# A change to a kernel

A Trainium2 kernel in raw Bass for eight cores. Each change is traced through the code before it is run; then its result is given, and at the end why.

## The inputs

From the reference program:

~~~python
kernel_name = 'mk_sandwich_d2_jaxref_1024_3e81e3'
~~~

The reference program's inputs, by name, type and shape, before any split over the cores:

~~~text
L0_attn_x: float32 [8, 4096, 1024]
L0_attn_gamma: float32 [1024]
L0_attn_w_qkv: float32 [3072, 1024]
L0_attn_w_out: float32 [1024, 1024]
L0_ffn_rhs: float32 [1024, 1024]
L1_attn_gamma: float32 [1024]
L1_attn_w_qkv: float32 [3072, 1024]
L1_attn_w_out: float32 [1024, 1024]
L1_ffn_qweights: int32 [6, 1024, 1024]
L1_ffn_scales: float32 [6, 1024, 64]
L1_ffn_biases: float32 [6, 1024]
L1_ffn_lora_a: float32 [6, 32, 1024]
L1_ffn_lora_b: float32 [6, 1024, 32]
L1_ffn_ln_gamma: float32 [3, 1024]
L1_ffn_ln_beta: float32 [3, 1024]
~~~

## The kernel

This version passes the check below. Parts that the changes do not touch are left out, as marked.

~~~python
import numpy as np
import ml_dtypes
import concourse.bass as bass
import concourse.mybir as mybir
from concourse.bass_utils import run_bass_kernel_spmd
F32 = mybir.dt.float32
BF16 = mybir.dt.bfloat16
I32 = mybir.dt.int32
AF = mybir.ActivationFunctionType
ALU = mybir.AluOpType
AX = mybir.AxisListType
BF = ml_dtypes.bfloat16
SEQ = 4096
D = 1024
NT = SEQ // 128
NQ = SEQ // 512
H = 8
DH = 128
NF = D // 128
SCALE_ATTN = float(DH) ** -0.5
C1 = float(np.sqrt(128.0))
MAGIC = 12582912.0
EPI_PART = 4
def _nop(e):
    return e.engine_nop() if hasattr(e, "engine_nop") else e.nop()
class Prog:
    ENGINES = ("sync", "vector", "scalar", "tensor", "gpsimd")
# ... lines 28 to 57 left out
    def sem(self, name):
        if name not in self.sems:
            self.sems[name] = self.nc.alloc_semaphore(name)
            self.counts[name] = 0
        return name
    def c(self, name):
        return self.counts.get(name, 0)
    def add(self, eng, fn, waits=(), inc=None, dma=False, chain=True):
        amt = 16 if dma else 1
        incs = inc if isinstance(inc, (list, tuple)) else ([inc] if inc else [])
        out = []
        for s in incs:
            self.sem(s)
            self.counts[s] += amt
            out.append((s, amt))
        ws = [(s, v) for (s, v) in waits if s is not None and v > 0]
        for s, _ in ws:
            self.sem(s)
        self.steps.append((eng, fn, ws, out[:1], dma, chain))
        for extra in out[1:]:
            self.steps.append((eng, _nop, [], [extra], False, True))
        return self.counts[incs[0]] if incs else 0
    def barrier(self):
        ws = [(s, self.c(s)) for s in self.counts if self.c(s) > 0]
        for eng in self.ENGINES:
            self.add(eng, _nop, waits=ws)
    def emit(self):
        steps = self.steps
        with self.nc.Block() as block:
            for eng_name in self.ENGINES:
                def mk(name):
                    def f(eng):
                        hw = {}
                        own = {}
                        for (e, fn, waits, incs, dma, chain) in steps:
                            if e != name:
                                continue
                            pend = []
                            if name != "tensor" and chain:
                                for (s, v) in own.items():
                                    if v > hw.get(s, 0):
                                        pend.append((s, v))
                                        hw[s] = v
                            for (s, v) in waits:
                                if v > hw.get(s, 0):
                                    pend.append((s, v))
                                    hw[s] = v
                            for (s, v) in pend[:-1]:
                                eng.wait_ge(self.sems[s], v)
                            inst = fn(eng)
                            if pend:
                                s, v = pend[-1]
                                inst._wait_ge(self.sems[s], v)
                            for (s, a) in incs:
                                inst.then_inc(self.sems[s], a)
                                if not dma:
                                    own[s] = own.get(s, 0) + a
                    return f
                getattr(block, eng_name)(mk(eng_name))
class Mem:
    def __init__(self, nc):
# ... lines 119 to 121 left out
        A = self._at
# ... lines 123 to 189 left out
        self.ps2 = [nc.alloc_psum_tensor(f"pp{i}", [128, 1024], F32) for i in range(4)]
# ... lines 191 to 193 left out
    def _at(self, name, shape, dtype, alias=None, sub=0):
        esize = {F32: 4, BF16: 2, I32: 4}[dtype]
        nbytes = int(np.prod(shape[1:])) * esize
        if alias is not None:
            off = self._offsets[alias] + sub
        else:
            off = self.off
            self.off += (nbytes + 31) & ~31
        t = self.nc.alloc_sbuf_tensor_at(name, shape, dtype, offset=off)
        self._offsets[name] = off
        return t
def col(M, i):
    return M.cols[:, i:i + 1]
def col2(M, i):
    return M.cols2[:, i:i + 1]
def emit_consts(p, M, io):
    nc = p.nc
    idb = nc.inline_tensor(np.eye(128, dtype=BF), "identb_c")
    p.add("sync", lambda e: e.dma_start(out=M.ident_bf[:], in_=idb.ap()),
          inc="dc", dma=True)
    p.add("vector", lambda e: e.memset(M.ones_col[:], 1.0), inc="vc")
    p.add("vector", lambda e: e.memset(M.onesK1[:], 1.0), inc="vc")
    p.add("vector", lambda e: e.memset(M.ones128[:], 1.0), inc="vc")
    p.add("vector", lambda e: e.memset(M.epscol[:], 1e-5), inc="vc")
    p.add("vector", lambda e: e.memset(M.eps11[:], 1e-5), inc="vc")
    for key, dst in (("gcols", M.gcol), ("lgcols", M.lgcol), ("lbcols", M.lbcol),
                     ("bcols", M.bcol)):
        if key in io:
            p.add("sync", lambda e, ap=io[key], dst=dst: e.dma_start(out=dst[:], in_=ap),
                  inc="dc", dma=True)
    p.dc = p.c("dc")
    p.vc = p.c("vc")
def engine_queues(p):
    def PE(fn, *waits, inc=False):
        p.add("tensor", fn, waits=[w for w in waits if w], inc="mm" if inc else None)
        return ("mm", p.c("mm"))
    def DV(fn, *waits):
        return ("ve", p.add("vector", fn, waits=[w for w in waits if w], inc="ve"))
    def AC(fn, *waits):
        return ("ae", p.add("scalar", fn, waits=[w for w in waits if w], inc="ae", chain=False))
    def GP(fn, *waits):
        return ("ge", p.add("gpsimd", fn, waits=[w for w in waits if w], inc="ge"))
    def DMA(out, in_, sem, *waits):
        v = p.add("sync", lambda e: e.dma_start(out=out, in_=in_),
                  waits=[w for w in waits if w], inc=sem, dma=True, chain=False)
        return (sem, v)
    return PE, DV, AC, GP, DMA
def rsqrt_eps(DV, var, y, vh, t, *waits):
    DV(lambda e: e.tensor_scalar(vh, var, 1e-5, -0.5, ALU.add, ALU.mult), *waits)
    DV(lambda e: e.tensor_scalar(y.bitcast(I32), vh.bitcast(I32), -0.5, 519526879.0,
                                 ALU.mult, ALU.add))
    for _ in range(3):
        DV(lambda e: e.scalar_tensor_tensor(t, y, y, vh, ALU.mult, ALU.mult))
        tok = DV(lambda e: e.tensor_scalar(y, t, 1.5, y, ALU.add, ALU.mult))
    return tok
def quantise_rhs(p, M, S, io, free):
    rhsT, rhs, rrow, rq = io["rhsT"], io["rhs"], io["rrow"], io["rq"]
    PE, DV, AC, GP, DMA = engine_queues(p)
    rb_free = None
    for o in range(NF):
        d = DMA(S.rb[:], rhsT[o * 128:(o + 1) * 128, :], "rb", rb_free, *free)
        yield
        rb_free = DV(lambda e, o=o: e.tensor_reduce(S.rmx[:, o:o + 1], S.rb[:], AX.X, ALU.max,
                                                    apply_absolute_value=True), d)
    DV(lambda e: e.tensor_scalar(S.rsc[:], S.rmx[:], 1e-12, 1.0 / 127.0, ALU.max, ALU.mult))
    d = DV(lambda e: e.reciprocal(S.rin[:], S.rsc[:]))
    for k, c in ((0, S.rsc), (1, S.rin)):
        st = ("rr", p.add("sync", lambda e, k=k, c=c: e.dma_start(
            out=rrow[k].rearrange("(o p) -> p o", p=128), in_=c[:], allow_slow_non_contiguous=True),
            waits=[d], inc="rr", dma=True, chain=False))
    yield
    ri_in = DMA(S.ri[:], rrow[1:2, :].broadcast_to([128, D]), "ri", st, *free)
    q_free = rb_free
    for j in range(NF):
# ... lines 268 to 276 left out
def fold_weights(p, M, S, io):
    qwT, scT, laN, lbT, wfold = (io[k] for k in ("qwT", "scT", "laN", "lbT", "wfold"))
    PE, DV, AC, GP, DMA = engine_queues(p)
    LORA = M.ps2[3]
# ... lines 281 to 283 left out
    def load_lora(i):
        lora_in[i] = [DMA(stg[k], src[i].rearrange("r (a b) -> r a b", b=256), f"fl{k}", stg_free)
                      for k, src in ((0, laN), (1, lbT))]
# ... lines 287 to 291 left out
    def load_q(n):
        i, j, s = n // NF, n % NF, n % 2
        q_in[n] = (DMA(S.fqi[:, s, :], qwT[i, j * 128:(j + 1) * 128, :], f"fq{s}", q_free[s]),
                   DMA(S.fsc[:, s, :], scT[i, 8 * j:8 * j + 8, :].unsqueeze(1).broadcast_to([8, 16, D]),
                       f"fs{s}", s_free[s]))
    def dequant(n):
        s = n % 2
        d1, d2 = q_in[n]
        qf = S.fqf[:, s, :]
        a = AC(lambda e: e.activation(qf, S.fqi[:, s, :], AF.Identity, bias=S.neg1[:],
                                      scale=1.0 / 7.5), d1, neg1_ok)
        s_free[s] = mul[n] = GP(lambda e: e.tensor_mul(qf, qf, S.fsc[:, s, :]), a, d2)
    def fold(n):
# ... lines 305 to 314 left out
        for hf in (0, 1):
            t = l_used = PE(lambda e, hf=hf: e.matmul(
                LORA[:, hf * 512:(hf + 1) * 512], S.fla[:, j * 128:(j + 1) * 128],
                S.flb[:, hf * 512:(hf + 1) * 512], start=True, stop=True, skip_group_check=True),
                *((lora_ok, lora_free) if hf == 0 else ()), inc=(hf == 1))
        if i % 2 == 0:
# ... lines 321 to 340 left out
def centre_biases(p, M, S, io, free):
    PE, DV, AC, GP, DMA = engine_queues(p)
    rb_free = None
    for i in range(3):
        d = DMA(S.rb[:], io["brow"][2 * i:2 * i + 1, :].broadcast_to([128, D]), "rb", rb_free, *free)
        yield
        rb_free = DV(lambda e: e.reduce_sum(S.fws[:, 0:1], S.rb[:], axis=AX.X), d)
        DV(lambda e: e.tensor_scalar(S.fws[:, 1:2], S.fws[:, 0:1], 1.0 / D, None, ALU.mult))
        DV(lambda e, i=i: e.tensor_scalar(M.bc[:, i, :], M.bcol[:, 2 * i, :], S.fws[:, 1:2], None,
                                          ALU.subtract), ("dc", p.dc))
class AttnMem:
    def __init__(self, nc, base):
# ... lines 353 to 355 left out
        def put(name, shape, dt, at=None):
            nonlocal off
            size = int(np.prod(shape[1:])) * {F32: 4, BF16: 2, I32: 4}[dt]
            o = off if at is None else at
            t = nc.alloc_sbuf_tensor_at("s_" + name, shape, dt, offset=o)
            if at is None:
                off += (size + 31) & ~31
            assert o + size <= self.end, (name, o + size, self.end)
            self.at[name] = o
            return t, o
# ... lines 366 to 403 left out
        self.q, _ = put("q", [128, 2, 8, 512], BF16, at=oxn)
        self.feat, _ = put("feat", [128, 2, 8, 512], BF16, at=owk)
        self.probs, _ = put("probs", [128, 4, 1024], BF16, at=oq)
        self.rb, _ = put("rb", [128, 1024], F32, at=owv + 8192)
        self.ri, _ = put("ri", [128, 1024], F32, at=owv + 12288)
        self.rq, _ = put("rq", [128, 512], BF16, at=owv + 10240)
        self.y, _ = put("y", [128, 2, 1024], F32, at=opr)
        self.rcp, _ = put("rcp", [128, 2, 512], F32, at=owv)
        self.hi, _ = put("hi", [128, 2, 512], BF16, at=owv + 4096)
        self.lo, _ = put("lo", [128, 2, 512], BF16, at=owv + 6144)
def emit_attn(p, M, S, io, layer, made=None, side=None, side_A=None):
    x_src, x_dst = io["x_src"], io["x_dst"]
    wqkvT, woutT, qspill = io["wqkvT"], io["woutT"], io["qspill"]
    gc = M.gcol[:, layer, :]
    PE, DV, AC, GP, DMA = engine_queues(p)
# ... lines 419 to 424 left out
    def load_x(t):
        b = t % 3
        x_in[t] = DMA(S.x[:, b, :], x_src[t * 128:(t + 1) * 128, :], f"sx{b}", x_free[b])
# ... lines 428 to 431 left out
    def prep_stats(t0):
# ... lines 433 to 440 left out
        a = AC(lambda e: e.activation(r8[:, 2:4], S.mv[:, :, 1], AF.Sqrt, bias=M.epscol[:]), d,
               ("vc", p.vc))
        DV(lambda e: e.reciprocal(y8[:, 0:2], r8[:, 2:4]), a)
        DV(lambda e: e.tensor_mul(r8[:, 0:2], r8[:, 0:2], y8[:, 0:2]))
        DV(lambda e: e.tensor_scalar(r8[:, 0:2], r8[:, 0:2], 32.0, 1e-12, ALU.mult, ALU.max))
        DV(lambda e: e.reciprocal(r8[:, 0:2], r8[:, 0:2]))
        DV(lambda e: e.scalar_tensor_tensor(cf[:, :, 1], r8[:, 0:2], 32.0, y8[:, 0:2], ALU.mult,
                                            ALU.mult))
# ... lines 449 to 458 left out
    def transposes(t):
        C, i, s = t // 4, t % 2, (t // 4) % 2
        for j in range(NF):
            tok = PE(lambda e, j=j, i=i: e.transpose(
                M.pb[i][:, j, :], S.prep[:, i, j * 128:(j + 1) * 128], M.ident_bf[:]),
                *((applied[t], pb_free[i], ("dc", p.dc)) if j == 0 else ()), inc=(j == NF - 1))
        prep_free[i] = tok
        ev = DV(lambda e, t=t, i=i, s=s: e.tensor_copy(
            S.xnT[:, s, :, (t % 4) * 128:(t % 4 + 1) * 128], M.pb[i][:]), tok, xnT_free[s])
        pb_free[i] = ev
        xn_ready[C] = ev
    w_in = {}
    def stage(m, fi):
        return S.wst[m * 8 + fi if m * 8 + fi < 20 else m * 8 + fi - 20]
    def load_w(m, off, tiles, *waits):
        for fi in tiles:
            w_in[m, fi] = DMA(stage(m, fi)[:], wqkvT[fi * 128:(fi + 1) * 128, off:off + D],
                              f"sw{m}{fi}", *waits)
    def cast_w(m, fi, eng):
# ... lines 478 to 482 left out
        elif eng == "a":
            tok = AC(lambda e: e.activation(wb[:, fi, :], src[:], AF.Copy, scale=g[:, fi:fi + 1]),
                     w_in[m, fi], gq_ok)
        else:
# ... lines 487 to 514 left out
    kv_last = None
    for C in range(NQ):
        s = C % 2
        xr = xn_ready.get(C)
# ... lines 519 to 521 left out
        def norm(i):
            nonlocal nn
            b = nn % 2
            mv = PE(lambda e, i=i, b=b: e.matmul(pf[4 + b], M.ones128[:], S.sq[:, i % 4, :],
                                                 start=True, stop=True, skip_group_check=True),
                    sq_tok[i], nrm_free[b], ("vc", p.vc), inc=True)
            sq_free[i % 4] = mv
            dst = S.kmax if i < 8 else S.qmax
            nrm_free[b] = DV(lambda e, i=i, b=b, C=C: e.reduce_max(
                dst[:, i % 8, C:C + 1], pf[4 + b], axis=AX.X), mv)
            nn += 1
        for g in range(24):
            b = ng % 4
            ng += 1
            wb, wt = ((S.wk, S.wq, S.wv)[g // 8], w_ok[g // 8].items())
            o = g % 8
            for fi in range(NF):
                if g < 16:
                    fn = lambda e, b=b, fi=fi, o=o, wb=wb, xn=xn: e.matmul(
                        pf[b], wb[:, fi, o * 128:(o + 1) * 128], xn[:, fi, :],
                        start=(fi == 0), stop=(fi == NF - 1))
                else:
                    tt, hf = o // 2, o % 2
                    fn = lambda e, b=b, fi=fi, tt=tt, hf=hf, xn=xn: e.matmul(
                        pf[b], xn[:, fi, tt * 128:(tt + 1) * 128],
                        S.wv[:, fi, hf * 512:(hf + 1) * 512],
                        start=(fi == 0), stop=(fi == NF - 1))
                tok = PE(fn, *((xr, grp_free[b], *wt) if fi == 0 else ()), inc=(fi == NF - 1))
            if g < 8:
                ev = AC(lambda e, o=o, b=b, C=C: e.activation(
                    S.kT[:, o, C * 512:(C + 1) * 512], pf[b], AF.Copy), tok, kt_free if C == NQ - 1 else None,
                    *(cast_all if C else ()))
                sq_tok[g] = GP(lambda e, o=o, C=C: e.tensor_mul(
                    S.sq[:, o % 4, :], S.kT[:, o, C * 512:(C + 1) * 512],
                    S.kT[:, o, C * 512:(C + 1) * 512]), ev, sq_free[g % 4])
                k_last = ev
            elif g < 16:
                ev = AC(lambda e, o=o, b=b: e.activation(S.qst[:, o, :], pf[b], AF.Copy),
                        tok, q_stored)
                sq_tok[g] = GP(lambda e, o=o: e.tensor_mul(
                    S.sq[:, o % 4, :], S.qst[:, o, :], S.qst[:, o, :]), ev, sq_free[g % 4])
                qe = ev
            else:
                ev = DV(lambda e, o=o, b=b, C=C: e.tensor_copy(
                    S.v[:, C * 4 + o // 2, (o % 2) * 512:(o % 2 + 1) * 512], pf[b]),
                    tok, *(cast_all if C else ()))
                v_last = ev
            grp_free[b] = ev
            if made is None and C == 0 and g < 16:
                cast_w(1 + g // 8, g % 8, "ag"[g % 2] if g < 8 else "vg"[g % 2])
                cast_all = [x for w in w_ok for x in w.items()]
            if g % 2 == 0 or g == 23:
                kt_free = next(extra, kt_free)
            if 3 <= g < 19:
                norm(g - 3)
            if g == 17:
                q_stored = DMA(qspill[C], S.qst[:], "sqs", qe, sq_tok[15])
                q_store[C] = q_stored
            if made is None and C + 1 < NQ:
                t = 4 * C + 4
                if g == 2:
                    prep_stats(t)
                elif g == 8:
                    transposes(t)
                elif g == 9:
                    transposes(t + 1)
                elif g == 10:
                    prep_stats(t + 2)
                elif g == 19:
                    transposes(t + 2)
                elif g == 20:
                    transposes(t + 3)
        xnT_free[s] = tok
    for _ in extra:
        pass
    if side_A:
        done = [(s, p.c(s)) for s in ("ve", "fo0", "fo1")]
        for eng in ("sync", "vector", "gpsimd"):
            p.add(eng, _nop, waits=done)
    A_mm = ("mm", p.c("mm"))
    sq_done = sq_tok[15]
    for C in range(1, NQ):
        DV(lambda e, C=C: e.tensor_max(S.kmax[:, :, C], S.kmax[:, :, C], S.kmax[:, :, C - 1]))
    DV(lambda e: e.tensor_scalar(S.negM[:], S.qmax[:], -0.5 * C1, None, ALU.mult))
    negM_ok = DV(lambda e: e.scalar_tensor_tensor(S.negM[:], S.kmax[:], -0.5 / C1, S.negM[:],
                                                  ALU.mult, ALU.add))
    q_in = {}
    q_free = [A_mm, A_mm]
    def load_q(qt):
        q_in[qt] = DMA(S.q[:, qt % 2, :, :], qspill[qt], f"sq{qt % 2}", q_free[qt % 2], q_store[qt])
    load_q(0)
    load_q(1)
    wo_in = [DMA(S.wost[fi][:], woutT[fi * 128:(fi + 1) * 128, :], f"sw0{fi}", A_mm)
             for fi in range(NF)]
    for fi in range(NF):
        for hf in (0, 1):
            DV(lambda e, fi=fi, hf=hf: e.bn_stats(
                S.bst[:, 0, hf, :], S.wost[fi][:, hf * 512:(hf + 1) * 512]), wo_in[fi])
        DV(lambda e: e.bn_aggr(S.mv[:, 0, :], S.bst[:, 0, :, :]))
        wo_ok = DV(lambda e, fi=fi: e.tensor_scalar(
            S.wo[:, fi, :], S.wost[fi][:], S.mv[:, 0, 0:1], None, ALU.subtract), A_mm)
    steps = [(qt, h, pr) for qt in range(NQ) for h in range(H) for pr in range(2 * qt + 2)]
    RS, MISC = pf[4], pf[5]
    PS = [M.ps2[0], M.ps2[1]]
    PO = [M.pb32[0][:], M.pb32[1][:]]
    st = {"rs": nrm_free[0], "misc": nrm_free[1]}
    s_free = [(grp_free[0], grp_free[1]), (grp_free[2], grp_free[3])]
    po_free = [pb_free[0], pb_free[1]]
    rcp_free = [None, None]
    hl_free = [None, None]
    probs_free = [q_stored, q_stored, q_stored, q_stored]
    feat_free = [wo_ok, wo_ok]
    y_free = [sq_done, sq_done]
    s_tok, last_S = {}, {}
    def pieces(qt, pr):
        if pr < 2 * qt:
            return [(2 * pr, 0, 0), (2 * pr + 1, 0, 512)]
        j = 2 * (pr - 2 * qt)
        return [(4 * qt + j, j * 128, 0), (4 * qt + j + 1, (j + 1) * 128, 512 - j * 128)]
    def width(qt, pr):
        return 1024 if pr < 2 * qt else (896 if pr == 2 * qt else 384)
    def emit_S(i):
        qt, h, pr = steps[i]
        b = i % 2
        for n, (kc, q0, c0) in enumerate(pieces(qt, pr)):
            s_tok[i] = PE(lambda e, kc=kc, q0=q0, c0=c0, b=b, h=h, qt=qt: e.matmul(
                PS[b][:, c0:c0 + 512 - q0], S.kT[:, h, kc * 128:(kc + 1) * 128],
                S.q[:, qt % 2, h, q0:512], start=True, stop=True, skip_group_check=True),
                *((q_in[qt], k_last, *s_free[b]) if n == 0 else ()), inc=(n == 1))
        last_S[qt] = s_tok[i]
    def emit_exp(i):
        qt, h, pr = steps[i]
        b, w, sl = i % 2, width(qt, pr), i % 4
        tok = AC(lambda e, b=b, w=w, sl=sl, h=h, qt=qt: e.activation(
            S.probs[:, sl, 0:w], PS[b][:, 0:w], AF.Exp, bias=S.negM[:, h, qt:qt + 1], scale=1.0),
            s_tok[i], negM_ok, probs_free[sl])
        s_free[b] = (tok,)
        if pr >= 2 * qt:
            step = 512 if pr == 2 * qt else 256
            view = S.probs[:, sl, 0:2 * step].rearrange("p (a b) -> p a b", b=step)[:, :, 0:128]
            tok = GP(lambda e, view=view: e.affine_select(
                view, view, [[0, 2], [1, 128]], ALU.is_ge, 0.0, base=0, channel_multiplier=-1), tok)
        return tok
    def emit_AV(i, ready):
        qt, h, pr = steps[i]
        po, sl = PO[h % 2], i % 4
        n = 2 * qt + 2
        for k, (kc, q0, c0) in enumerate(pieces(qt, pr)):
            first, last = (pr == 0 and k == 0), (pr == n - 1 and k == 1)
            tok = PE(lambda e, kc=kc, q0=q0, c0=c0, sl=sl, h=h, po=po, first=first, last=last: e.matmul(
                po[:, q0:512], S.v[:, kc, h * 128:(h + 1) * 128], S.probs[:, sl, c0:c0 + 512 - q0],
                start=first, stop=last, skip_group_check=True),
                *((ready, v_last, po_free[h % 2]) if k == 0 else ()), inc=last)
        return tok
    def emit_RS(i, toks):
        qt, h, pr = steps[i]
        for k, (kc, q0, c0) in enumerate(pieces(qt, pr - 1) + pieces(qt, pr)):
            sl = (i - 1 + k // 2) % 4
            if qt == 0:
                out, ones = RS[:, q0:512], M.ones128[:]
                first = k == 0
            else:
                out, ones = RS[32 * k:32 * k + 32, q0:512], M.ones128[:, 0:32]
                first = pr == 1
            tok = PE(lambda e, out=out, ones=ones, sl=sl, c0=c0, q0=q0, first=first, pr=pr, qt=qt: e.matmul(
                out, ones, S.probs[:, sl, c0:c0 + 512 - q0], start=first,
                stop=(pr == 2 * qt + 1), skip_group_check=True),
                *((st["rs"], *toks) if k == 0 else ()), inc=(k == 3))
        probs_free[(i - 1) % 4] = probs_free[i % 4] = tok
        return tok
    def head_end(qt, h, av, rs):
        k = h % 2
        hi, lo = S.hi[:, k, :], S.lo[:, k, :]
        DV(lambda e: e.tensor_copy(hi, RS), rs, hl_free[k], wo_ok)
        d = DV(lambda e: e.tensor_sub(lo, RS, hi))
        st["rs"] = d
        def later():
            w = S.sel[:, 1 if qt == 0 else 0, :]
            PE(lambda e: e.matmul(MISC, w, hi, start=True, stop=False, skip_group_check=True),
               d, st["misc"], sel_ok)
            t = PE(lambda e: e.matmul(MISC, w, lo, start=False, stop=True, skip_group_check=True),
                   inc=True)
            hl_free[k] = t
            r = DV(lambda e: e.reciprocal(S.rcp[:, k, :], MISC), t)
            st["misc"] = r
            f = DV(lambda e: e.tensor_mul(S.feat[:, qt % 2, h, :], PO[k], S.rcp[:, k, :]),
                   av, feat_free[qt % 2])
            po_free[k] = f
            st["feat", qt] = f
        return later
    xb_in, xb_free = {}, [A_mm, A_mm, A_mm]
    x_free_A = list(x_free)
    def load_xb(t):
        b = t % 3
        xb_in[t] = DMA(S.x[:, b, :], x_src[t * 128:(t + 1) * 128, :], f"sx{b}", xb_free[b], x_free_A[b])
    for t in range(3):
        load_xb(t)
    def out_group(qt, n):
        tt, hf = n // 2, n % 2
        t, ys = qt * 4 + tt, tt % 2
        for fi in range(NF):
            tok = PE(lambda e, fi=fi, tt=tt, hf=hf: e.matmul(
                MISC, S.feat[:, qt % 2, fi, tt * 128:(tt + 1) * 128],
                S.wo[:, fi, hf * 512:(hf + 1) * 512], start=(fi == 0), stop=(fi == NF - 1),
                skip_group_check=True),
                *((st["feat", qt], st["misc"], wo_ok) if fi == 0 else ()), inc=(fi == NF - 1))
        feat_free[qt % 2] = tok
        DV(lambda e: e.bn_stats(S.bst[:, 0, hf, :], MISC), tok)
        st["misc"] = DV(lambda e: e.tensor_copy(S.y[:, ys, hf * 512:(hf + 1) * 512], MISC), y_free[ys])
        if hf == 1:
            DV(lambda e: e.bn_aggr(S.mv[:, 0, :], S.bst[:, 0, :, :]))
            rsqrt_eps(DV, S.mv[:, 0, 1:2], S.y8[:, 0:1], S.t8[:, 0:1], S.t8[:, 1:2])
            b = t % 3
            r = DV(lambda e: e.scalar_tensor_tensor(
                S.x[:, b, :], S.y[:, ys, :], S.y8[:, 0:1], S.x[:, b, :], ALU.mult, ALU.add), xb_in[t])
            y_free[ys] = r
            xb_free[b] = DMA(x_dst[t * 128:(t + 1) * 128, :], S.x[:, b, :], f"so{b}", r)
            if t + 3 < NT:
                load_xb(t + 3)
    N = len(steps)
    more = side(p, M, S, io, (A_mm, wo_ok)) if side else iter(())
    emit_S(0)
    emit_S(1)
    ready = {}
    todo = []
    out_q = []
    for i in range(N):
        qt, h, pr = steps[i]
        ready[i] = emit_exp(i)
        if i + 2 < N:
            emit_S(i + 2)
        if pr == 0 and h == 0:
            if qt > 0 and qt + 1 < NQ:
                q_free[(qt + 1) % 2] = last_S[qt - 1]
                load_q(qt + 1)
        av = emit_AV(i, ready[i])
        if pr % 2 == 1:
            rs = emit_RS(i, [ready[i - 1], ready[i]])
        if pr == 2 * qt + 1:
            todo.append((i + 2, head_end(qt, h, av, rs)))
        while todo and todo[0][0] <= i:
            todo.pop(0)[1]()
            if h == 0 and qt > 0 and ("feat", qt - 1) in st and not out_q and pr <= 2:
                out_q = [(qt - 1, n) for n in range(8)]
        if i > 150 and i % 8 == 4:
            next(more, None)
        per = max(1, (2 * qt + 2) * H // 10)
        if out_q and (i % per == 0):
            out_group(*out_q.pop(0))
    for _, f in todo:
        f()
    for n in range(8):
        out_group(NQ - 1, n)
class MidMem:
    def __init__(self, nc, S):
        def put(name, shape, dt, at):
            return nc.alloc_sbuf_tensor_at("m_" + name, shape, dt, offset=at)
        k = S.at["kT"]
        self.x = put("x", [128, 10, 1024], F32, k)
        self.d = put("d", [128, 2, 1024], F32, k + 40960)
        self.y = put("y", [128, 2, 1024], F32, k + 49152)
        self.rs = put("rs", [128, 1024], F32, k + 57344)
        self.junk = put("junk", [128, 1024], BF16, k + 61440)
        small = k + 63488
        def col(name, shape, dt=F32):
            nonlocal small
            t = put(name, shape, dt, small)
            small += (int(np.prod(shape[1:])) * 4 + 31) & ~31
            assert small <= k + 65536
            return t
        self.bst, self.bs2 = col("bst", [128, 2, 6]), col("bs2", [128, 2, 6])
        self.mv, self.mv2 = col("mv", [128, 2, 2]), col("mv2", [128, 2, 2])
        self.amax, self.sd, self.rstd = [col(n, [128, 2]) for n in ("amax", "sd", "rstd")]
        self.ls, self.inv, self.eps = col("ls", [128, 2]), col("inv", [128, 2]), col("eps", [128, 3, 2])
        self.sum, self.ssq = col("sum", [128, 2, 2]), col("ssq", [128, 2])
        self.m1, self.v1, self.s1 = [col(n, [128, 2]) for n in ("m1", "v1", "s1")]
        self.r1, self.nb1 = col("r1", [128, 2]), col("nb1", [128, 2])
        self.sv, self.sve, self.l2 = [col(n, [128, 2]) for n in ("sv", "sve", "l2")]
        self.cf, self.nb = col("cf", [128, 2]), col("nb", [128, 2])
        self.q = put("q", [128, 4, 1024], BF16, S.at["v"])
        self.xn = [put(f"xn{C}", [128, 8, 512], BF16,
                       S.at["v"] + (C + 1) * 8192 if C < 7 else S.at["xnT"]) for C in range(NQ)]
        self.w = put("w", [128, 8, 1024], BF16, S.at["xnT"] + 8192)
        self.qT = put("qT", [128, 2, 8, 128], BF16, S.at["sq"])
def emit_mid(p, M, S, Z, io):
    x_src, x_dst, wqkvT = io["x_src"], io["x_dst"], io["wqkvT"]
    PE, DV, AC, GP, DMA = engine_queues(p)
    ident = M.ident_bf[:]
    TRQ = M.pb
    TRX = [b.bitcast(BF16).rearrange("p (a b) -> p a b", b=128) for b in M.pf[4:6]]
    NB = NT // 2
    F = {"x": [None] * 10, "xs": [None] * 10, "d": [None] * 2, "q": [None] * 4, "y": [None] * 2,
         "qT": [None] * 2, "trq": [None] * 2, "trx": [None] * 2, "ps": [None] * 2,
         "prep": [None] * 2, "st": [None] * 3}
    x_in, d_tok, q_tok, qT_tok, y_tok, x2_tok, xn_tok, rdy = {}, {}, {}, {}, {}, {}, {}, {}
    def X(t):
        return Z.x[:, t % 10, :]
    def load_x(t):
        x_in[t] = DMA(X(t), x_src[t * 128:(t + 1) * 128, :], f"mx{t % 10}", F["x"][t % 10],
                      F["xs"][t % 10])
    gc = M.gcol[:, 1, :]
    gq_ok = DV(lambda e: e.tensor_scalar(S.gq[:], gc, SCALE_ATTN, None, ALU.mult), ("dc", p.dc))
    wlist = [(m, fi) for m in range(3) for fi in range(NF)]
    w_in = {}
    def load_w(n):
        m, fi = wlist[n]
        off = (D, 0, 2 * D)[m]
        w_in[n] = DMA(S.x[:, n % 3, :], wqkvT[fi * 128:(fi + 1) * 128, off:off + D], f"sx{n % 3}",
                      F["st"][n % 3])
    def cast_w(n):
        m, fi = wlist[n]
        wb, g = ((S.wk, gc), (S.wq, S.gq[:]), (S.wv, gc))[m]
        F["st"][n % 3] = GP(lambda e: e.tensor_scalar(
            wb[:, fi, :], S.x[:, n % 3, :], g[:, fi:fi + 1], 0.0, ALU.mult, ALU.add),
            w_in[n], gq_ok)
        if n + 3 < 24:
            load_w(n + 3)
    def P1(n):
        for i in (0, 1):
            t = 2 * n + i
            for hf in (0, 1):
                DV(lambda e, t=t, hf=hf: e.bn_stats(Z.bst[:, hf, :], X(t)[:, hf * 512:hf * 512 + 512]),
                   x_in[t])
            a = DV(lambda e, i=i: e.bn_aggr(Z.mv[:, i, :], Z.bst[:]), rdy.get("d1"))
            d_tok[t] = AC(lambda e, t=t, i=i: e.activation(
                Z.d[:, t % 2, :], X(t), AF.Identity, bias=Z.mv[:, i, 0:1], scale=-1.0),
                a, F["d"][t % 2])
        rdy["sd"] = AC(lambda e: e.activation(Z.sd[:], Z.mv[:, :, 1], AF.Sqrt, bias=M.epscol[:]),
                       a, rdy.get("p2"), ("vc", p.vc))
        rdy["d1"] = rdy["sd"]
    def P2(n):
        for i in (0, 1):
            t = 2 * n + i
            DV(lambda e, t=t, i=i: e.tensor_reduce(Z.amax[:, i:i + 1], Z.d[:, t % 2, :], AX.X, ALU.max,
                                                   apply_absolute_value=True), d_tok[t])
    def P3(n):
        DV(lambda e: e.reciprocal(Z.rstd[:], Z.sd[:]), rdy["sd"])
        DV(lambda e: e.tensor_mul(Z.ls[:], Z.amax[:], Z.rstd[:]))
        DV(lambda e: e.tensor_scalar(Z.ls[:], Z.ls[:], 1e-12, 1.0 / 127.0, ALU.max, ALU.mult))
        DV(lambda e: e.reciprocal(Z.ls[:], Z.ls[:]))
        DV(lambda e: e.scalar_tensor_tensor(Z.inv[:], Z.ls[:], -1.0, Z.rstd[:], ALU.mult, ALU.mult))
        rdy["p2"] = DV(lambda e: e.scalar_tensor_tensor(Z.eps[:, n % 3, :], Z.ls[:], 1e-5, Z.ls[:],
                                                        ALU.mult, ALU.mult))
        for i in (0, 1):
            t = 2 * n + i
            r = DV(lambda e, t=t, i=i: e.tensor_scalar(
                Z.d[:, t % 2, :], Z.d[:, t % 2, :], Z.inv[:, i:i + 1], MAGIC, ALU.mult, ALU.add))
            q_tok[t] = F["d"][t % 2] = AC(lambda e, t=t: e.activation(
                Z.q[:, t % 4, :], Z.d[:, t % 2, :], AF.Copy, bias=-MAGIC), r, F["q"][t % 4])
    def Q(t):
        i = t % 2
        for j in range(NF):
            tok = PE(lambda e, j=j: e.transpose(TRQ[i][:, j, :], Z.q[:, t % 4, j * 128:(j + 1) * 128],
                                                ident),
                     *((q_tok[t], F["trq"][i], ("dc", p.dc)) if j == 0 else ()), inc=(j == NF - 1))
        F["q"][t % 4] = tok
        qT_tok[t] = F["trq"][i] = AC(lambda e: e.activation(Z.qT[:, i, :, :], TRQ[i], AF.Copy), tok,
                                     F["qT"][i])
    g_tok = {}
    def G(t):
        i = t % 2
        for hf in (0, 1):
            for j in range(NF):
                tok = PE(lambda e, j=j, hf=hf: e.matmul(
                    M.ps2[i][:, hf * 512:(hf + 1) * 512], Z.qT[:, i, j, :],
                    Z.w[:, j, hf * 512:(hf + 1) * 512], start=(j == 0), stop=(j == NF - 1)),
                    *((qT_tok[t], w_ok, F["ps"][i]) if j == 0 else ()), inc=(j == NF - 1))
        F["qT"][i] = g_tok[t] = tok
    def Y(t):
        i = t % 2
        y = F["ps"][i] = DV(lambda e: e.scalar_tensor_tensor(
            Z.y[:, i, :], M.ps2[i][:], 1.0, Z.rs[:], ALU.mult, ALU.mult,
            accum_out=Z.sum[:, 0, i:i + 1]), g_tok[t], rs_ok, F["y"][i])
        y_tok[t] = rdy["jk"] = AC(lambda e: e.activation(
            Z.junk[:], Z.y[:, i, :], AF.Square, accum_out=Z.ssq[:, i:i + 1]), y, rdy.get("e1"),
            rdy.get("jk"))
    def E1(n):
        DV(lambda e: e.tensor_scalar(Z.m1[:], Z.sum[:, 0, :], 1.0 / D, None, ALU.mult))
        DV(lambda e: e.tensor_mul(Z.v1[:], Z.m1[:], Z.m1[:]))
        DV(lambda e: e.scalar_tensor_tensor(Z.v1[:], Z.ssq[:], 1.0 / D, Z.v1[:], ALU.mult,
                                            ALU.subtract), y_tok[2 * n + 1])
        d = rdy["e1"] = DV(lambda e: e.tensor_add(Z.v1[:], Z.v1[:], Z.eps[:, n % 3, :]))
        rdy["s1"] = AC(lambda e: e.activation(Z.s1[:], Z.v1[:], AF.Sqrt), d)
    def E2(n):
        DV(lambda e: e.reciprocal(Z.r1[:], Z.s1[:]), rdy["s1"], rdy.get("z"))
        d = DV(lambda e: e.scalar_tensor_tensor(Z.nb1[:], Z.m1[:], -1.0, Z.r1[:], ALU.mult, ALU.mult))
        for i in (0, 1):
            t = 2 * n + i
            a = rdy["z"] = AC(lambda e, i=i: e.activation(
                Z.y[:, i, :], Z.y[:, i, :], AF.Identity, bias=Z.nb1[:, i:i + 1],
                scale=Z.r1[:, i:i + 1]), d)
            x2_tok[t] = F["y"][i] = GP(lambda e, t=t, i=i: e.tensor_add(X(t), X(t), Z.y[:, i, :]),
                                       a, d_tok[t])
            F["xs"][t % 10] = DMA(x_dst[t * 128:(t + 1) * 128, :], X(t), f"mo{t % 10}", x2_tok[t])
    def L1(n):
        for i in (0, 1):
            t = 2 * n + i
            for hf in (0, 1):
                DV(lambda e, t=t, hf=hf: e.bn_stats(Z.bs2[:, hf, :], X(t)[:, hf * 512:hf * 512 + 512]),
                   x2_tok[t])
            d = DV(lambda e, i=i: e.bn_aggr(Z.mv2[:, i, :], Z.bs2[:]), rdy.get("sv"))
        AC(lambda e: e.activation(Z.sv[:], Z.mv2[:, :, 1], AF.Sqrt), d, rdy.get("l1"))
        rdy["sv"] = AC(lambda e: e.activation(Z.sve[:], Z.mv2[:, :, 1], AF.Sqrt, bias=M.epscol[:]))
    def L2(n):
        DV(lambda e: e.reciprocal(Z.sve[:], Z.sve[:]), rdy["sv"])
        DV(lambda e: e.tensor_mul(Z.l2[:], Z.sv[:], Z.sve[:]))
        rdy["l1"] = DV(lambda e: e.tensor_scalar(Z.l2[:], Z.l2[:], 32.0, 1e-12, ALU.mult, ALU.max))
        DV(lambda e: e.reciprocal(Z.l2[:], Z.l2[:]))
        DV(lambda e: e.scalar_tensor_tensor(Z.cf[:], Z.l2[:], 32.0, Z.sve[:], ALU.mult, ALU.mult),
           rdy.get("xn"))
        d = rdy["l1"] = DV(lambda e: e.scalar_tensor_tensor(Z.nb[:], Z.mv2[:, :, 0], -1.0, Z.cf[:],
                                                            ALU.mult, ALU.mult))
        for i in (0, 1):
            t = 2 * n + i
            xn_tok[t] = F["x"][t % 10] = rdy["xn"] = AC(lambda e, t=t, i=i: e.activation(
                S.prep[:, i, :], X(t), AF.Identity, bias=Z.nb[:, i:i + 1], scale=Z.cf[:, i:i + 1]),
                d, F["prep"][i])
            if t + 10 < NT:
                load_x(t + 10)
    def T(t):
        i = t % 2
        for j in range(NF):
            tok = PE(lambda e, j=j: e.transpose(TRX[i][:, j, :], S.prep[:, i, j * 128:(j + 1) * 128],
                                                ident),
                     *((xn_tok[t], F["trx"][i], ("dc", p.dc)) if j == 0 else ()), inc=(j == NF - 1))
        F["prep"][i] = tok
        F["trx"][i] = AC(lambda e: e.activation(
            Z.xn[t // 4][:, :, t % 4 * 128:(t % 4 + 1) * 128], TRX[i], AF.Copy), tok)
    for t in range(4):
        load_x(t)
    w_ok = DMA(Z.w[:], io["rq"].rearrange("j p o -> p j o"), "mw")
    rs_ok = DMA(Z.rs[:], io["rrow"][0:1, :].broadcast_to([128, D]), "mr")
    for t in range(4, 10):
        load_x(t)
# ... lines 956 to 994 left out
        def put(name, shape, dt, at=None):
            nonlocal off
            size = int(np.prod(shape[1:])) * {F32: 4, BF16: 2, I32: 4}[dt]
            o = off if at is None else at
            t = nc.alloc_sbuf_tensor_at("f_" + name, shape, dt, offset=o)
            if at is None:
                off += (size + 31) & ~31
            assert o + size <= end, (name, o + size, end)
            return t, o
# ... lines 1004 to 1022 left out
def emit_f1(p, M, F, io):
    wfold, brow, x_src, x_dst = io["wfold"], io["brow"], io["x_src"], io["x_dst"]
    PE, DV, AC, GP, DMA = engine_queues(p)
    pf = M.pf
    ident = M.ident_bf[:]
    ST, TR = M.pb32[1], M.pb[0]
    S = {"h_free": [None] * 6, "prep_free": [None] * 4, "xp_free": [None] * 2, "tr_free": None,
# ... lines 1030 to 1036 left out
    def load_xp(t):
        b = t % 2
        xp_in[t] = DMA(F.xp[:, b, :], x_src[t * 128:(t + 1) * 128, :], f"fx{b}", S["xp_free"][b])
    def pro_stats(t):
# ... lines 1041 to 1049 left out
        prepped[t] = S["xp_free"][b] = AC(lambda e: e.activation(
            F.prep[:, k, :], xs, AF.Identity, bias=cf[:, 1:2], scale=cf[:, 0:1]), d,
            S["prep_free"][k])
        if t + 2 < NT:
            load_xp(t + 2)
    def pro_transpose(t):
        g, k = t // 4, t % 4
        for j in range(NF):
            tok = PE(lambda e, j=j: e.transpose(TR[:, j, :], F.prep[:, k, j * 128:(j + 1) * 128],
                                                ident),
                     *((prepped[t], S["tr_free"], ("dc", p.dc)) if j == 0 else ()),
                     inc=(j == NF - 1))
        S["prep_free"][k] = tok
        hb = h_buf[g]
        h_ready[g] = S["tr_free"] = AC(lambda e: e.activation(
            F.h[hb][:, :, t % 4 * 128:(t % 4 + 1) * 128], TR, AF.Copy), tok,
            S["h_free"][hb] if g > 5 else None)
    def bank():
        b = S["nm"] % 6
        S["nm"] += 1
        return b
    def stat(oc, sq):
        k, s = sq
        t = PE(lambda e: e.matmul(ST, M.ones128[:], F.sq[:, k, :], start=(oc == 0),
                                  stop=(oc == NF - 1), skip_group_check=True),
               s, *((S["st_free"], ("vc", p.vc)) if oc == 0 else ()), inc=True)
        S["sq_free"][k] = t
        return t
    def Y1(g, blk, hook):
        i, hb, yb = 2 * blk, h_buf[g], g % 4
        sqt = []
        for oc in range(NF):
            b = bank()
            for j in range(NF):
                tok = PE(lambda e, j=j, oc=oc, b=b: e.matmul(
                    pf[b], F.w[i][:, j, oc * 128:(oc + 1) * 128], F.h[hb][:, j, :],
                    start=(j == 0), stop=(j == NF - 1)),
# ... lines 1087 to 1092 left out
            S["nsq"] += 1
            sqt.append((k, GP(lambda e, oc=oc, k=k: e.tensor_mul(
                F.sq[:, k, :], F.yg[yb][:, oc, :], F.yg[yb][:, oc, :]), ev, S["sq_free"][k])))
            if oc >= 3:
# ... lines 1097 to 1099 left out
        k = g % 2
        rs = F.r[:, k, :]
        def norm():
            for o in range(NF - 3, NF):
                t = stat(o, sqt[o])
            S["st_free"] = a = AC(lambda e: e.activation(
                rs, ST, AF.Sqrt, bias=M.epscol[:], scale=1.0 / D), t, S["r_free"][k], ("vc", p.vc))
            DV(lambda e: e.reciprocal(rs, rs), a)
        def act(ocs):
            for oc in ocs:
                n = S["nu"] % 2
                S["nu"] += 1
                d = DV(lambda e, oc=oc, n=n: e.tensor_mul(F.u[:, n, :], F.yg[yb][:, oc, :], rs),
                       S["u_free"][n])
                g_ready[g] = S["u_free"][n] = AC(lambda e, oc=oc, n=n: e.activation(
                    F.yg[yb][:, oc, :], F.u[:, n, :], AF.Gelu, bias=M.lbcol[:, blk, oc:oc + 1],
                    scale=M.lgcol[:, blk, oc:oc + 1]), d, ("dc", p.dc))
            S["r_free"][k] = d
        return {1: [norm], 3: [lambda: act((0, 1))], 4: [lambda: act((2, 3))],
                5: [lambda: act((4, 5))], 6: [lambda: act((6, 7))]}
    def Y2(g, blk, hook):
        i, hb, yb = 2 * blk + 1, h_buf[g], g % 4
        for oc in range(NF):
            b = bank()
            for j in range(NF):
                tok = PE(lambda e, j=j, oc=oc, b=b: e.matmul(
                    pf[b], F.w[i][:, j, oc * 128:(oc + 1) * 128], F.yg[yb][:, j, :],
                    start=(j == 0), stop=(j == NF - 1)),
# ... lines 1128 to 1135 left out
    def load_xf(t):
        b = t % 2
        xf_in[t] = DMA(F.xf[:, b, :], x_src[t * 128:(t + 1) * 128, :], f"fr{b}", S["xf_free"][b])
    def Y2_last(g, hook):
        hb, yb = h_buf[g], g % 4
        def tile(tt):
# ... lines 1142 to 1144 left out
            for hf in (0, 1):
                b = bank()
                bs.append(b)
                for j in range(NF):
                    PE(lambda e, j=j, b=b, hf=hf: e.matmul(
                        pf[b], F.yg[yb][:, j, cols], F.w[5][:, j, hf * 512:(hf + 1) * 512],
                        start=(j == 0), stop=False, skip_group_check=True),
                        *((g_ready[g], w_ready[5], S["m_free"][b], h_ready[g]) if j == 0 else ()))
                PE(lambda e, b=b, hf=hf: e.matmul(
                    pf[b], F.s32[:], F.b5[:, hf * 512:(hf + 1) * 512], start=False, stop=False,
                    skip_group_check=True), b5_ok)
                for c in range(4):
                    tok = PE(lambda e, c=c, b=b, hf=hf: e.matmul(
                        pf[b][:, c * 128:(c + 1) * 128], F.h[hb][:, hf * 4 + c, cols], ident,
                        start=False, stop=(c == 3), skip_group_check=True), inc=(c == 3))
                DV(lambda e, b=b, hf=hf: e.bn_stats(F.bst[:, hf, :], pf[b]), tok)
                if hf == 0:
# ... lines 1162 to 1167 left out
            for hf, b in enumerate(bs):
                a = S["m_free"][b] = AC(lambda e, b=b, hf=hf: e.activation(
                    F.yf[:, k, hf * 512:(hf + 1) * 512], pf[b], AF.Identity, bias=rr[:, 1:2],
                    scale=rr[:, 0:1]), d, S["yf_free"][k], b5_ok)
            xb = t % 2
            o = S["yf_free"][k] = GP(lambda e: e.tensor_add(
# ... lines 1174 to 1185 left out
    def load_w(i):
        w_ready[i] = DMA(F.w[i][:], wfold[i], f"fw{i}")
# ... lines 1188 to 1190 left out
    def at(slot, fn):
        if slot < 0:
            fn()
        else:
            plan[slot // 8][slot % 8].append(fn)
    for t in range(4):
        pro_stats(t)
# ... lines 1198 to 1221 left out
        def hook(oc, u=u):
            for fn in plan[u][oc]:
                fn()
# ... lines 1225 to 1231 left out
def _new_prog():
    nc = bass.Bass("TRN2", target_bir_lowering=False, dynamic_dma_scratch_size=512)
    p = Prog(nc)
    p.probs_gate_g = [None, None]
    M = Mem(nc)
    return nc, p, M
def _finish(p):
    p.add("sync", _nop, waits=[(s, p.c(s)) for s in ("do0", "do1")])
    p.emit()
def build_fused_program():
    nc, p, M = _new_prog()
    S = AttnMem(nc, M._offsets["sqjunk"])
    x = nc.dram_tensor("x", [SEQ, D], F32, kind="ExternalInput").ap()
    out = nc.dram_tensor("out", [SEQ, D], F32, kind="ExternalOutput").ap()
    xbuf = nc.dram_tensor("xbuf", [SEQ, D], F32, kind="Internal").ap()
    wqkvT0 = nc.dram_tensor("wqkvT0", [D, 3 * D], F32, kind="ExternalInput").ap()
    woutT0 = nc.dram_tensor("woutT0", [D, D], F32, kind="ExternalInput").ap()
    wqkvT1 = nc.dram_tensor("wqkvT1", [D, 3 * D], F32, kind="ExternalInput").ap()
    woutT1 = nc.dram_tensor("woutT1", [D, D], F32, kind="ExternalInput").ap()
    gcols = nc.dram_tensor("gcols", [128, 2, 8], F32, kind="ExternalInput").ap()
    rhsT = nc.dram_tensor("rhsT", [D, D], F32, kind="ExternalInput").ap()
    qwT = nc.dram_tensor("qwT", [6, D, D], I32, kind="ExternalInput").ap()
    scT = nc.dram_tensor("scT", [6, 64, D], F32, kind="ExternalInput").ap()
    laN = nc.dram_tensor("laN", [6, 32, D], F32, kind="ExternalInput").ap()
    brow = nc.dram_tensor("brow", [6, D], F32, kind="ExternalInput").ap()
    lbT = nc.dram_tensor("lbT", [6, 32, D], F32, kind="ExternalInput").ap()
    lgcols = nc.dram_tensor("lgcols", [128, 3, 8], F32, kind="ExternalInput").ap()
    lbcols = nc.dram_tensor("lbcols", [128, 3, 8], F32, kind="ExternalInput").ap()
    bcols = nc.dram_tensor("bcols", [128, 6, 8], F32, kind="ExternalInput").ap()
    wfold = nc.dram_tensor("wfold", [6, 128, 8, D], BF16, kind="Internal").ap()
    rrow = nc.dram_tensor("rrow", [2, D], F32, kind="Internal").ap()
    rq = nc.dram_tensor("rq", [8, 128, D], BF16, kind="Internal").ap()
    rhs = nc.dram_tensor("rhs", [D, D], F32, kind="ExternalInput").ap()
    qspill = nc.dram_tensor("qspill", [NQ, 128, H, 512], BF16, kind="Internal").ap()
# ... lines 1266 to 1269 left out
    emit_attn(p, M, S, io, 0, side=quantise_rhs)
# ... lines 1271 to 1276 left out
    emit_attn(p, M, S, io, 1, made, side_A=fold_weights, side=centre_biases)
# ... lines 1278 to 1303 left out
def kernel(**inputs):
    ins = {k: np.asarray(v) for k, v in inputs.items()}
    w = _layout_weights(ins)
    xs = [np.ascontiguousarray(ins["L0_attn_x"][b]) for b in range(8)]
    cores = list(range(8))
    nc = build_fused_program()
    in_maps = [dict(w, x=xs[b]) for b in range(8)]
    res = run_bass_kernel_spmd(nc, in_maps, core_ids=cores)
    return np.stack([res.results[b]["out"] for b in range(8)], axis=0)
~~~

## The check

Each version is built for the chip and then run in the instruction-level simulator with its race detector on. The run must end, and the outputs must be finite and agree with the reference within bounds. A version can fail by a data race, a semaphore race, a deadlock, NaN or inf, wrong values, a read of memory that it has not written, or a refusal by the build. The simulator fills memory that was never written with NaN and refuses most reads of bytes that still belong to an earlier tile.

## Change 1, to the kernel above

~~~diff
--- before.py
+++ after.py
@@ -695,20 +695,24 @@
         DV(lambda e: e.tensor_copy(hi, RS), rs, hl_free[k], wo_ok)
         d = DV(lambda e: e.tensor_sub(lo, RS, hi))
         st["rs"] = d
-        def later():
+        def totals():
             w = S.sel[:, 1 if qt == 0 else 0, :]
             PE(lambda e: e.matmul(MISC, w, hi, start=True, stop=False, skip_group_check=True),
                d, st["misc"], sel_ok)
-            t = PE(lambda e: e.matmul(MISC, w, lo, start=False, stop=True, skip_group_check=True),
-                   inc=True)
-            hl_free[k] = t
-            r = DV(lambda e: e.reciprocal(S.rcp[:, k, :], MISC), t)
-            st["misc"] = r
+            st["tot", k] = hl_free[k] = PE(lambda e: e.matmul(
+                MISC, w, lo, start=False, stop=True, skip_group_check=True), inc=True)
+            st["misc"] = None
+        def divide():
+            l = st["misc"] = AC(lambda e: e.activation(S.rcp[:, k, :], MISC, AF.Ln), st["tot", k],
+                                po_free[k], A_mm)
+            r = AC(lambda e: e.activation(S.rcp[:, k, :], S.rcp[:, k, :], AF.Exp, scale=-1.0), l)
             f = DV(lambda e: e.tensor_mul(S.feat[:, qt % 2, h, :], PO[k], S.rcp[:, k, :]),
-                   av, feat_free[qt % 2])
+                   av, feat_free[qt % 2], r)
             po_free[k] = f
             st["feat", qt] = f
-        return later
+            if h == H - 1 and qt + 1 < NQ:
+                out_q.extend((qt, n) for n in range(8))
+        return totals, divide
     xb_in, xb_free = {}, [A_mm, A_mm, A_mm]
     x_free_A = list(x_free)
     def load_xb(t):
@@ -745,6 +749,7 @@
     ready = {}
     todo = []
     out_q = []
+    next_out = 0
     for i in range(N):
         qt, h, pr = steps[i]
         ready[i] = emit_exp(i)
@@ -757,17 +762,18 @@
         av = emit_AV(i, ready[i])
         if pr % 2 == 1:
             rs = emit_RS(i, [ready[i - 1], ready[i]])
-        if pr == 2 * qt + 1:
-            todo.append((i + 2, head_end(qt, h, av, rs)))
         while todo and todo[0][0] <= i:
             todo.pop(0)[1]()
-            if h == 0 and qt > 0 and ("feat", qt - 1) in st and not out_q and pr <= 2:
-                out_q = [(qt - 1, n) for n in range(8)]
+        if pr == 2 * qt + 1:
+            totals, divide = head_end(qt, h, av, rs)
+            todo += [(i + 2, totals), (i + (2 if qt == 0 else 4), divide)]
+            todo.sort(key=lambda x: x[0])
         if i > 150 and i % 8 == 4:
             next(more, None)
-        per = max(1, (2 * qt + 2) * H // 10)
-        if out_q and (i % per == 0):
+        per = max(1, (2 * qt + 2) * H // 11)
+        if out_q and i >= next_out and st["misc"]:
             out_group(*out_q.pop(0))
+            next_out = i + per
     for _, f in todo:
         f()
     for n in range(8):
~~~

### Trace

1. The hunks in order.
   - `head_end` is split into `totals` (two matmuls into MISC = `pf[5]`, then `st["misc"] = None`) and `divide`. The VectorE `reciprocal` becomes ScalarE `AF.Ln` plus `AF.Exp` with scale -1 on `S.rcp[:, k, :]`. `divide` also extends `out_q`.
   - `next_out = 0` is added.
   - The pop loop now runs before `head_end`. `totals` is due at i+2 and `divide` at i+4 (i+2 when qt == 0). The refill of `out_q` leaves the loop.
   - `per` uses 11 instead of 10, and `out_group` is gated by `i >= next_out and st["misc"]`.

2. Can two heads' totals overlap in MISC?
   - qt=0: heads end at i=1,3,...,15. Head 0 ends at 1. At i=3 both its functions pop, then head 1 is appended. Equal keys keep their order under the stable sort, so totals precede divide.
   - qt=1: heads end at 19,23,...,47. Head 0 has totals at 21 and divide at 23, and head 1 has totals at 25.
   - Longer blocks only widen the gap. For the last head, `for _, f in todo` runs totals, then divide.
   - Totals and divide therefore strictly alternate.

3. Who may write MISC while `st["misc"]` is None? A None token would drop the wait. `out_group` in the loop is blocked by `and st["misc"]`, and the next `totals` comes after `divide`, which sets `st["misc"]` to the Ln token. The tail `out_group(NQ - 1, n)` calls run after the last `divide`. The Ln is the only reader of the totals, and the next PE writer waits on it. After an `out_group` the token is the VectorE copy, which chains behind `bn_stats`. Bank `pf[5]` never has two engines on it at once.

4. Is `PO[k]` overwritten before the delayed `feat` multiply? `emit_AV` takes `po_free[h % 2]` when it is emitted, before the pops of that step.
   - qt=0: head 0 ends at 1, divide at 3, head 2 starts at 4.
   - Across to qt=1: head 6 ends at 13, divide at 15, and the next head 0 starts at 16.
   - qt=1: head 0 ends at 19, divide at 23, head 2 starts at 24.
   - qt=7: head length is 16, so head 2 starts 17 steps after the end, against a delay of 4.

   The margin is one step at the tightest, yet the token is always the new `f`. `hl_free[k]` is set at i+2, and the next `head_end` with the same k comes at i+4 or later.

5. What orders the ScalarE accesses to `S.rcp`? The AC queue has `chain=False`, so nothing is implicit.
   - The Exp rereads what the Ln wrote and waits `l`.
   - The multiply waits `r`.
   - The next Ln on the same k waits `po_free[k]`, which is the multiply of head h-2; head h-1 touched only the other index.
   - Before the first use the bytes at `owv` held `S.wv` and then `S.wost[4]`. The Ln waits `A_mm`, after PE's last read of `S.wv`. It also waits `st["tot", k]`, whose matmul waited `d` on VectorE, behind everything chained there, `wo_ok` included.

   The slice spans 4096 bytes from `owv`; `hi` starts at +4096, and the side's `rb` and `rq` at +8192 and beyond. This holds.

6. Is `feat[qt % 2]` rewritten before its output groups are emitted? All eight groups of qt-2 must be out before the first divide of qt. From qt=1 on, the gate blocks the two steps e+2 and e+3 after each head end e.
   - Block qt=1, steps 16 to 47, per = 32//11 = 2. Divide of the last qt=0 head is at 17. Groups come at 17, 19, 23 (21 and 22 blocked), 27, 31, 35, 39, 43. That is eight; the next write of buffer 0 is the divide at 57.
   - Block qt=2, 48 steps, per = 4, heads end 53, 59, ... Filled at 51. Groups at 51, 57, 63, 69, 75, 81, 87, 93. Eight, before the refill at 99 and before buffer 1 is rewritten by head 0 of qt=3 (end 103, divide 107).
   - Block qt=3, per = 5: 99, 104, 109, 115, 120, 125, 131, 136.
   - Block qt=7, 128 steps, per = 11: seven intervals of at most 13 after the start fit.

   No group is left in `out_q` at the end, and tiles keep the order 0 to 31, so `xb_in[t]` exists when it is used.

7. Does a group start before its features are complete? `out_q.extend` runs after `st["feat", qt] = f` for h = 7. Earlier heads' multiplies lie before it on the chained VectorE queue. For qt=7 the extension is skipped, and the tail calls follow the last `divide`. `out_q` is bound before any call of the closure and is never rebound.

8. Could the new waits form a cycle? Each token is the count of a step already added to `p.steps`. Ln waits earlier PE and VectorE steps, Exp waits Ln, the multiply waits Exp. The sync stores and `load_q` also wait only on earlier steps. Every edge points backward in one list, and each queue follows that list, so no cycle exists. The `ae` semaphore has ScalarE as its only incrementer, and a wait there on `l` is met by an earlier instruction.

9. Are operands and late bindings legal? ScalarE may read PSUM in fp32 (the Trainium skill's page "PSUM — Partial Sum Buffer"), and it writes fp32 SBUF. `w` is local to `totals`; `hi`, `lo`, `k`, `qt`, `h` are fixed per `head_end` call. Activations without a bias already occur, and so do activations with a float scale. `po_free[k]` may be None at first in layer 1, where its source is left out, and `add` tolerates the filtered value.

10. Does Ln then Exp give the reciprocal? The argument is a sum of exponentials, positive. `hi` plus `lo` reproduces it closely, so its logarithm is finite wherever the old reciprocal was. Even for a logarithm near -60, fp32 rounding gives a relative error near 4e-6 after the Exp. Per the page "ScalarE: Activation LUTs", exp is within 400 ULP, roughly 5e-5, far below bf16 rounding of `feat`. That page also names a set holding both exp and ln, and switching costs time only. It gives no accuracy figure for ln, so this point keeps a small doubt. A sum that underflows to zero would have failed the old division too.

11. RS is left to check. `head_end` still runs in the iteration of the head's last `emit_RS`, and the next `emit_RS` reads the fresh `st["rs"]`. Moving it after the pops only changes VectorE order.

12. No fault was found. The riskiest new access is the ScalarE read of MISC together with its write of `S.rcp`. It is closed by `st["tot", k], po_free[k], A_mm` on the Ln and by the `st["misc"]` gate. The forecast is a pass, the remaining risk lying in the accuracy of Ln and in lines left out.

Verdict before the run: it passes the check (chance of passing: 88 in 100).

### Result

The version passed the check. It also gave the right result on a Trainium2 chip.

## Why change 1 passed

A near version failed with a data race:

~~~text
RaceCondition: Single-core race (core 0)
READ(s_feat_170) without proper synchronization with prior op WRITE(s_feat_170) which is DVE instruction #664, but this READ is only synchronized with DVE instructions through #663.
Prior Instruction I-2065 : DVE TensorTensor wait:S[ae]>=326 out=[dt.bfloat16@s_feat_170_set+4096:[[8192, 128], [1, 512]]] in=[dt.float32@pp3_set:[[1024, 128], [1, 512]], dt.float32@s_rcp_176_set:[[1024, 128], [1, 512]]] op=AluOpType.mult  update:S[ve]++1
[cut]
~~~

From that version to this one:

~~~diff
--- before.py
+++ after.py
@@ -750,4 +750,5 @@
     todo = []
     out_q = []
+    next_out = 0
     for i in range(N):
         qt, h, pr = steps[i]
@@ -770,7 +771,8 @@
         if i > 150 and i % 8 == 4:
             next(more, None)
-        per = max(1, (2 * qt + 2) * H // 10)
-        if out_q and i % per == 0 and st["misc"]:
+        per = max(1, (2 * qt + 2) * H // 11)
+        if out_q and i >= next_out and st["misc"]:
             out_group(*out_q.pop(0))
+            next_out = i + per
     for _, f in todo:
         f()
~~~

The place that decides is the reuse of `S.feat[:, qt % 2, ...]`. All eight output groups of a block must be emitted before the first `divide` two blocks later. `next_out = i + per` with `i >= next_out` only postpones a group that the `st["misc"]` gate blocks. Block 1's groups fall at i = 51, 57, ..., 93, before block 3's first `divide` at 107.

The near version's `i % per == 0` loses a blocked slot. Recounted (not run), block 1's groups there fall at 64, 72, 76, 84, 88, 96, 102 and 108. The last comes after the `divide` at 107, and its `st["feat", qt]` token is the old one.

The message fits: the write is a product of pp3 and `s_rcp` slice 0 into feat +4096, in elements slot 1, head 0. The reader, likely the `out_group` matmul, is ordered only through #663, likely the `tensor_sub` whose token `totals` waited on. `emit_AV` picks up `po_free[0]` only at 112.

The rule comes from the code: a wait covers only the token known at emission.

The trace in hindsight. Step 6 decided it, and its lists recount correctly: 17 to 43, 51 to 93 and 99 to 136, eight each.

Step 5 has one false number, harmless: "The slice spans 4096 bytes from `owv`". One `[:, k, :]` slice is 512 fp32, 2048 bytes; the two together make 4096, so `hi` at +4096 is still clear.

The result settles step 10's doubt on Ln accuracy for these inputs, with the chip run agreeing. It also covers step 9's left-out source of the first `po_free[k]` in layer 1.

To carry over. When emission of queued readers of a double buffer is gated by a second condition, count by hand that every reader is emitted before the slot's next writer, since a modulo test loses blocked turns where a next-allowed index only delays them.
